# A change to a kernel

A Trainium2 kernel in raw Bass. Each change is traced through the code before it is run; then its result is given, and at the end why.

## The inputs

The reference program's inputs, by name, type and shape:

~~~text
x: float32 [8, 256, 512]
ctx_2048: float32 [8, 256, 512]
L0_xattn_Wh: float32 [4, 128, 128]
L0_xattn_wg_w: float32 [512, 512]
L0_xattn_wo_w: float32 [512, 512]
L0_xattn_gn_gamma: float32 [512]
L0_xattn_gn_beta: float32 [512]
L0_ffn_w1: float32 [1408, 512]
L0_ffn_w2: float32 [512, 1408]
L0_ffn_w3: float32 [1408, 512]
L1_xattn_Wi: float32 [1536, 16]
L1_xattn_bi: float32 [16]
L1_xattn_Wf: float32 [1536, 16]
L1_xattn_bf: float32 [16]
L1_xattn_ln_scale: float32 [512]
L1_ffn_norm_w: float32 [512]
L1_ffn_gate_w: float32 [32, 512]
L1_ffn_w13: float32 [32, 512, 512]
L1_ffn_w2: float32 [32, 256, 512]
L1_ffn_shared_gate_w: float32 [512, 256]
L1_ffn_shared_up_w: float32 [512, 256]
L1_ffn_shared_down_w: float32 [256, 512]
~~~

## The kernel

This version passes the check below. Parts that the changes do not touch are left out, as marked.

~~~python
from contextlib import ExitStack, contextmanager
import numpy as np
import concourse.bass as bass
from concourse import mybir
ALU = mybir.AluOpType
ACT = mybir.ActivationFunctionType
AX = mybir.AxisListType
F32 = mybir.dt.float32
BF16 = mybir.dt.bfloat16
I32 = mybir.dt.int32
U32 = mybir.dt.uint32
ds = bass.ds
P = 128
B, S, D = 8, 256, 512
KD = D // P
CB = S // P
T = B * S
NT = T // P
# ... lines 19 to 32 left out
NE, TOPK, FI = 32, 4, 256
CAP = 2 * T * TOPK // NE
RT = CAP // P
KI = FI // P
ROUTES = NE * RT
class Steps:
    def __init__(self, eng, sem):
        self.eng, self.sem, self.n, self.base = eng, sem, 0, 0
    def did(self, ins):
        ins.then_inc(self.sem, 1)
        self.n += 1
    def settle(self):
        self.eng.wait_ge(self.sem, self.base + self.n)
    def then(self, ins):
        self.did(ins)
        self.settle()
    @contextmanager
    def loop(self, lo, hi, per):
        before = self.n
        with self.eng.Fori(lo, hi) as i:
            self.base, self.n = (i - lo) * per + before, 0
            yield i
            assert self.n == per, f"{self.sem}: {self.n} steps in a round"
        self.base, self.n = 0, before + (hi - lo) * per
def shape_constants():
# ... lines 58 to 67 left out
    ident = np.eye(P, dtype=np.float32)
    future = np.where(r[:, None] <= r[None, :], 0.0, MASKED).astype(np.float32)
    before = (r[:, None] < r[None, :]).astype(np.float32)
# ... lines 71 to 76 left out
def program(nc, a, out, upto=99):
    with ExitStack() as top:
        held = [ExitStack(), []]
        def sem(name):
            held[1].append(held[0].enter_context(nc.semaphore(name)))
            return held[1][-1]
# ... lines 83 to 85 left out
                def _(pool):
                    nums = sorted(s.num for s in held[1])
                    runs = [n for n in nums if n - 1 not in nums]
                    for lo in runs:
                        hi = next(n for n in range(lo, 257) if n not in nums)
                        pool.sem_clear(range(lo, hi))
            held[0].close()
            held[:] = [ExitStack(), []]
        def scratch_dram(name, shape, dt=F32):
            return nc.dram_tensor(name, shape, dt, kind="Internal").ap()
        def psum(st, name, shape, dt=F32):
            return st.enter_context(nc.psum_tensor(name, shape, dt))
        def sbuf(st, name, shape, dt=F32):
            return st.enter_context(nc.sbuf_tensor(name, shape, dt))
        x = sbuf(top, "x_res", [P, NT, D])
# ... lines 101 to 106 stand in the diff
            w_mean = sbuf(st, "w_mean", [P, 3])
            raw = sbuf(st, "raw", [P, KF * D])
# ... lines 109 to 122 stand in the diff
                @block.sync
                def _(sp):
                    sp.dma_start(out.rearrange("b (c p) d -> p (b c) d", p=P), x[:]).then_inc(dumped, 16)
                    sp.wait_ge(dumped, 16)
        held[0].close()
class Norm:
# ... lines 129 to 136 left out
    def stats(self, steps, sources, eps):
# ... lines 138 to 144 left out
        self.nc.vector.tensor_scalar(self.ve[:, 0:len(sources)], self.mv[:, 0:len(sources), 1], eps, None,
                                     ALU.add).then_inc(self.var_ready, 1)
    def power(self, pool, powers, n, lanes):
        pool.wait_ge(self.var_ready, n)
        self.nc.gpsimd.tensor_tensor(self.rstd[:, 0:lanes], self.ve[:, 0:lanes],
                                     powers[:, 0:1].to_broadcast([P, lanes]), ALU.pow).then_inc(self.rstd_ready, 1)
def retention(nc, st, sem, sbuf, psum, a, x, x_rows, ctx_rows, ident, powers, tern, w_mean, raw, upto):
# ... lines 152 to 162 left out
    def load_raw(eng, j):
        src = a[f"L0_ffn_{names[j]}"].rearrange("(j p) d -> p j d", p=P)
        eng.dma_start(raw[:].rearrange("p (j d) -> p j d", j=src.shape[1]), src).then_inc(raw_in, 16)
    def abs_sum(act, j):
        act.wait_ge(raw_in, 16 * (j + 1))
        nc.scalar.activation(tern[names[j]][:], raw[:], ACT.Abs, accum_out=rsum[:, j:j + 1]).then_inc(abs_done, 1)
# ... lines 169 to 177 left out
    with ExitStack() as sa:
# ... lines 179 to 187 left out
        xt = sbuf(sa, "xt", [P, KD, S])
# ... lines 189 to 195 left out
        fill_done, dve_step = sem("fill_done"), sem("r_dve_step")
        setup_ps, setup_sb = sem("setup_ps"), sem("setup_sb")
        xn_ready, xt_ps, ct_ps, xt_sb, ct_sb = (sem(n) for n in ("xn_ready", "xt_ps", "ct_ps", "xt_sb", "ct_sb"))
        q_ps, v_ps, w_ps, q_sb, v_sb, w_sb = (sem(n) for n in ("q_ps", "v_ps", "w_ps", "q_sb", "v_sb", "w_sb"))
        scored, a_ready, ctx_used = sem("scored"), sem("a_ready"), sem("ctx_used")
        block = sa.enter_context(nc.Block())
        @block.sync
        def _(sp):
            sp.dma_start(x[:, 0:CB, :], x_rows[:, 0:CB, :]).then_inc(x_in[0], 16)
            sp.dma_start(ident[:], a["consts"][:, C_ID:C_ID + P]).then_inc(ident_in, 16)
# ... lines 206 to 220 left out
        def _(pool):
            steps = Steps(pool, pool_step)
            nc.gpsimd.memset(zeros[:], 0.0).then_inc(fill_done, 1)
            nc.gpsimd.memset(powers[:, 0:1], -0.5).then_inc(fill_done, 1)
            nc.gpsimd.memset(powers[:, 1:2], -1.0).then_inc(fill_done, 1)
            nc.gpsimd.memset(ones[:], 1.0).then_inc(fill_done, 1)
            pool.wait_ge(fill_done, 4)
            norm.power(pool, powers, 1, CB)
            with pool.Fori(0, B - 1) as b:
                norm.power(pool, powers, b + 2, CB)
            ternary(pool, steps, 0)
# ... lines 232 to 289 left out
        def _(pe):
# ... lines 291 to 304 left out
            def turn(dst, src, done):
                for k in range(KD):
                    last = nc.tensor.transpose(dst[:, k * P:(k + 1) * P], src[:, k * P:(k + 1) * P], ident[:])
                last.then_inc(done, 1)
# ... lines 309 to 354 left out
    with ExitStack() as sb_:
# ... lines 356 to 364 left out
        wo_in, dve_step = sem("wo_in"), sem("gn_dve_step")
        o_ps, y_ready, y_ps, y_scaled, z_ready, p_ps, x_added = (
            sem(n) for n in ("o_ps", "y_ready", "y_ps", "y_scaled", "z_ready", "p_ps", "x_added"))
        block = sb_.enter_context(nc.Block())
        @block.sync
        def _(sp):
            sp.dma_start(wo[:], a["L0_xattn_wo_w"].rearrange("(k p) n -> p k n", p=P)).then_inc(wo_in, 16)
            sp.dma_start(gam[:], a["L0_xattn_gn_gamma"].rearrange("(k p) -> p k", p=P),
                         allow_slow_non_contiguous=True).then_inc(wo_in, 16)
            sp.dma_start(bet[:], a["L0_xattn_gn_beta"].rearrange("(k p) -> p k", p=P),
                         allow_slow_non_contiguous=True).then_inc(wo_in, 16)
            load_raw(sp, 1)
            sp.wait_ge(pool_step, 2 * ROUND_STEPS)
            load_raw(sp, 2)
        @block.gpsimd
        def _(pool):
            steps = Steps(pool, pool_step)
            steps.n = ROUND_STEPS
            norm.power(pool, powers, 1, CB)
            norm.power(pool, powers, 2, CB)
            ternary(pool, steps, 1)
            with pool.Fori(2, B) as b:
                norm.power(pool, powers, b + 1, CB)
            ternary(pool, steps, 2)
# ... lines 389 to 441 left out
        def _(dve):
            steps = Steps(dve, dve_step)
            def normalise(b):
# ... lines 445 to 447 left out
                for c in range(CB):
                    nc.vector.tensor_scalar(y[:, c, :], o_bank[c][:], norm.mv[:, c, 0:1], norm.rstd[:, c:c + 1],
                                            ALU.subtract, ALU.mult).then_inc(y_ready, 1)
            def gate(b):
                for c in range(CB):
                    dve.wait_ge(y_scaled, 2 * b + c + 1)
                    z = zt[:, c, :].rearrange("p (k n) -> p k n", n=P)
                    nc.vector.tensor_tensor(z, z, wt[:, :, ds(S * b + c * P, P)], ALU.mult).then_inc(z_ready, 1)
            def residual(b):
                for c in range(CB):
                    dve.wait_ge(p_ps, 2 * b + c + 1)
                    nc.vector.tensor_tensor(x[:, ds(CB * b + c, 1), :], x[:, ds(CB * b + c, 1), :], p_bank[c][:],
                                            ALU.add).then_inc(x_added, 1)
            normalise(0)
            with steps.loop(0, B - 1, 4) as b:
                gate(b)
                normalise(b + 1)
# ... lines 465 to 471 stand in the diff
    identb = sbuf(st, "identb", [P, P], BF16)
    xn = sbuf(st, "f_xn", [P, D])
    big = sbuf(st, "f_big", [P, 1])
    deq = sbuf(st, "f_deq", [P, 2])
# ... lines 476 to 494 left out
    dve_step, act_step = sem("f_dve_step"), sem("f_act_step")
# ... lines 496 to 502 left out
    for src, dst in (("w1", w1t), ("w3", w3t)):
        for k in range(KD):
            for j0 in range(0, KF, KA):
                n = min(KA, KF - j0)
                jobs.append(([tern[src][:, (j0 + j) * D + k * P:(j0 + j) * D + (k + 1) * P] for j in range(n)],
                             dst[:, k, j0 * P:(j0 + n) * P].rearrange("p (j n) -> p j n", n=P)))
    for f0 in range(0, KF, 2):
# ... lines 510 to 518 stand in the diff
    @block.tensor
    def _(pe):
        pe.wait_ge(idb_ready, 1)
        for n, (pieces, _) in enumerate(jobs):
# ... lines 523 to 534 left out
        def up(t, first=False):
            pe.wait_ge(xqt_sb, t + 1)
            for bank, wgt, done, freed in ((g_bank, w1t, g_ps, sil_ready), (u_bank, w3t, u_ps, u_used)):
                if not first:
                    pe.wait_ge(freed, t)
                for n in range(3):
                    lo, hi = 512 * n, min(512 * n + 512, F0)
                    for k in range(KD):
                        last = nc.tensor.matmul(bank[:, n, 0:hi - lo], xqt[:, k, :], wgt[:, k, lo:hi],
                                                start=k == 0, stop=k == KD - 1)
                last.then_inc(done, 1)
        def down(t):
            pe.wait_ge(hq_ready, t + 1)
            for k in range(KF):
                last = nc.tensor.transpose(tab[:, k, :] if k < KA else tbb[:, k - KA, :], hq[:, k * P:(k + 1) * P], identb[:])
                if k == KA - 1:
                    last.then_inc(hta_ps, 1)
            last.then_inc(htb_ps, 1)
            pe.wait_ge(hta_sb, t + 1)
            pe.wait_ge(htb_sb, t + 1)
            for k in range(KF):
                last = nc.tensor.matmul(ta[:], hqt[:, k, :], w2t[:, k, :], start=k == 0, stop=k == KF - 1)
            last.then_inc(o_ps, 1)
        turn_x(0)
        up(0, first=True)
# ... lines 560 to 573 left out
    def _(act):
        for n, (pieces, dst) in enumerate(jobs):
            if n % 2:
                act.wait_ge(wt_ps, n + 1)
                nc.scalar.copy(dst, (tab, tbb)[n % 2][:, 0:len(pieces), :]).then_inc(wt_sb[n % 2], 1)
        def copy_x(t):
            act.wait_ge(xqt_ps, t + 1)
            nc.scalar.copy(xqt[:], tbb[:, 0:KD, :]).then_inc(xqt_sb, 1)
# ... lines 582 to 587 left out
        def copy_h(t):
            act.wait_ge(hta_ps, t + 1)
            nc.scalar.copy(hqt[:, 0:KA, :], tab[:, 0:KA, :]).then_inc(hta_sb, 1)
            act.wait_ge(htb_ps, t + 1)
            nc.scalar.copy(hqt[:, KA:KF, :], tbb[:, 0:KF - KA, :]).then_inc(htb_sb, 1)
# ... lines 593 to 605 left out
    def _(dve):
        steps = Steps(dve, dve_step)
        nc.vector.tensor_copy(identb[:], ident[:]).then_inc(idb_ready, 1)
# ... lines 609 to 660 left out
def mlstm(nc, st, sem, sbuf, psum, scratch_dram, a, x, ctx_rows, ident, powers, upto):
# ... lines 662 to 669 left out
    with ExitStack() as sa:
# ... lines 671 to 681 left out
        stored = [sem(f"m_stored{u}") for u in range(2)]
        dve_step, xn_ready, xt_ps, ct_ps, xt_sb, ct_sb, g_ps, g_sb = (
            sem("m_" + n) for n in ("dve_step", "xn_ready", "xt_ps", "ct_ps", "xt_sb", "ct_sb", "g_ps", "g_sb"))
        block = sa.enter_context(nc.Block())
        @block.sync
        def _(sp):
# ... lines 688 to 695 left out
            def store(b, u):
                sp.wait_ge(xt_sb, 2 * b + 2)
                sp.dma_start(qt_d[ds(b, 1)].rearrange("b p n -> p (b n)"),
                             qt[:, u].rearrange("p k n -> p (k n)")).then_inc(stored[u], 16)
                sp.wait_ge(ct_sb, 2 * b + 2)
                sp.dma_start(kt_d[ds(b, 1)].rearrange("b p n -> p (b n)"),
                             kt[:, u].rearrange("p k n -> p (k n)")).then_inc(stored[u], 16)
                sp.wait_ge(g_sb, b + 1)
                for k in range(2):
                    sp.dma_start(gate_d[k, ds(b, 1)].rearrange("b h s -> (b h) s"),
                                 gts[k * NH:(k + 1) * NH, u, :]).then_inc(stored[u], 16)
# ... lines 707 to 716 left out
        def _(pool):
            with pool.Fori(0, B) as b:
                norm.power(pool, powers, b + 1, CB)
# ... lines 720 to 800 left out
    with ExitStack() as sg:
# ... lines 802 to 804 left out
        i_in, soft_ready, fl_in, dve_step, act_step, g_ready, fl_ready, t_ps, t_sb, negm_ready, negm_out = (
            sem("d_" + n) for n in ("i_in", "soft_ready", "fl_in", "dve_step", "act_step", "g_ready", "fl_ready",
                                    "t_ps", "t_sb", "negm_ready", "negm_out"))
        block = sg.enter_context(nc.Block())
        @block.sync
        def _(sp):
            sp.dma_start(fg[:], gate_d[1].rearrange("b h s -> (b h) s")).then_inc(i_in, 16)
            sp.dma_start(ig[:], gate_d[0].rearrange("b h s -> (b h) s")).then_inc(i_in, 16)
            sp.wait_ge(negm_ready, 1)
            sp.dma_start(negm_d, negm[:]).then_inc(negm_out, 16)
            sp.wait_ge(negm_out, 16)
        @block.scalar
        def _(act):
            steps = Steps(act, act_step)
            act.wait_ge(i_in, 32)
            steps.then(nc.scalar.activation(soft[:], fg[:], ACT.Abs))
            steps.then(nc.scalar.activation(soft[:], soft[:], ACT.Exp, scale=-1.0))
            nc.scalar.activation(soft[:], soft[:], ACT.Ln, bias=1.0).then_inc(soft_ready, 1)
            act.wait_ge(fl_in, 1)
            nc.scalar.activation(fl[:], fl[:], ACT.Exp, scale=-1.0).then_inc(fl_ready, 1)
# ... lines 825 to 840 left out
        def _(pe):
            for n, (src, ready) in enumerate(((g, g_ready), (fl, fl_ready))):
                pe.wait_ge(ready, 1)
                for c in range(CB):
                    last = nc.tensor.transpose(tg[:, (2 * n + c) * P:(2 * n + c + 1) * P], src[:, c * P:(c + 1) * P], ident[:])
                last.then_inc(t_ps, 1)
    GR = 2 * NG
    with ExitStack() as sh:
# ... lines 849 to 867 left out
        cst_in = sem("h_cst_in")
# ... lines 869 to 874 left out
        block = sh.enter_context(nc.Block())
# ... lines 876 to 901 left out
        def _(pool):
# ... lines 903 to 930 left out
            pool.sem_inc(x_added, OPEN_X)
# ... lines 932 to 938 left out
        def _(act):
# ... lines 940 to 948 left out
            def take(i, k):
# ... lines 950 to 953 left out
                nc.scalar.copy(hr[:, u, :, HG * g4:HG * (g4 + 1), :], pvb[par][:]).then_inc(h_sb, 1)
# ... lines 955 to 957 left out
            act.sem_inc(d_ready, OPEN_D)
            act.sem_inc(h_sb, OPEN_H)
# ... lines 960 to 971 left out
        def _(pe):
# ... lines 973 to 992 left out
            pe.sem_inc(pv_ps, OPEN_PV)
# ... lines 994 to 1002 left out
        def _(dve):
            steps = Steps(dve, dve_step)
            dve.wait_ge(cst_in, 32)
            def weigh(i, k):
# ... lines 1007 to 1010 left out
                nc.vector.scalar_tensor_tensor(cm[:, par], qk[:, :, 0:3 * P], float(DH) ** -0.5,
                                               dm[:, par].rearrange("p j c n -> p j (c n)"),
                                               ALU.mult, ALU.mult).then_inc(c_ready, 1)
            def divide(b, u, i):
# ... lines 1015 to 1020 left out
                nc.vector.tensor_tensor(hb[:], hr[:, u, :, :, 0:DH], nrm[:].unsqueeze(3).to_broadcast([P, CB, NH, DH]),
                                        ALU.mult).then_inc(h_read, 1)
                dve.wait_ge(h_read, OPEN_R + b + 1)
                steps.then(nc.vector.tensor_reduce(mu[:], hb[:], AX.X, ALU.add))
                nc.vector.tensor_scalar(mu[:], mu[:], 1.0 / DH, None, ALU.mult).then_inc(hc_in, 1)
            def variance(b):
                dve.wait_ge(sq_ready, b + 1)
                steps.then(nc.vector.tensor_reduce(var[:], sq[:], AX.X, ALU.add))
                nc.vector.tensor_scalar(var[:], var[:], 1.0 / DH, M_EPS, ALU.mult, ALU.add).then_inc(var_ready, 1)
            dve.sem_inc(c_ready, OPEN_C)
            dve.sem_inc(h_read, OPEN_R)
            with steps.loop(0, B // 2, 12) as i:
                for k in range(GR):
                    weigh(i, k)
                    if k == NG + 1:
                        divide(2 * i, 0, i)
                    if k == NG + 3:
# ... lines 1038 to 1050 stand in the diff
    w13_in = [sem(f"w13_in{u}") for u in range(2)]
    w2_in = [sem(f"w2_in{u}") for u in range(2)]
    def load_w13(eng, e, u):
        eng.dma_start(w13[:, u], a["L1_ffn_w13"][ds(e, 1)].rearrange("e (k p) f -> p (e k) f", p=P)).then_inc(w13_in[u], 16)
    def load_w2(eng, e, u):
        eng.dma_start(w2[:, u], a["L1_ffn_w2"][ds(e, 1)].rearrange("e (k p) f -> p (e k) f", p=P)).then_inc(w2_in[u], 16)
    with ExitStack() as sa:
        nw = sbuf(sa, "norm_w", [P, D])
        gw = sbuf(sa, "gate_w", [NE, D])
        gwt = sbuf(sa, "gate_wt", [P, KD, NE])
        sg = sbuf(sa, "sh_gate", [P, KD, FI])
# ... lines 1062 to 1071 left out
        av = sbuf(sa, "e_av", [P, KI, S])
# ... lines 1073 to 1078 left out
        (e_in, w_in, gwt_ps, gwt_sb, dve_step, xl_ready, base_ready, ms_ready, me_ready, rr_ready, r_ready, r_free,
         r_ps, rt_sb, l_ps, l_sb, g_ps, u_ps, sil_ready, av_ready, d_ps, added) = (
            sem("e_" + n) for n in ("in", "w_in", "gwt_ps", "gwt_sb", "dve_step", "xl_ready", "base_ready", "ms_ready",
# ... lines 1082 to 1085 left out
        block = sa.enter_context(nc.Block())
        @block.sync
        def _(sp):
# ... lines 1089 to 1097 left out
            sp.sem_inc(r_free, OPEN)
            with sp.Fori(0, B // 2) as i:
                for u in range(2):
                    b = 2 * i + u
                    sp.wait_ge(r_ready, b + 1)
                    sp.dma_start(r_d[ds(S * b, S), :].rearrange("(c p) d -> p c d", p=P), r[:, u]).then_inc(r_out[u], 16)
                    sp.wait_ge(r_out[u], 16 * i + 16)
                    sp.sem_inc(r_free, 1)
        @block.gpsimd
        def _(pool):
            pool.sem_inc(base_ready, OPEN)
            with pool.Fori(0, B) as b:
                norm.power(pool, powers, b + 1, CB)
                pool.wait_ge(me_ready, b + 1)
                nc.gpsimd.tensor_tensor(rr[:], me[:], powers[:, 0:1].to_broadcast([P, CB]), ALU.pow).then_inc(rr_ready, 1)
                pool.wait_ge(xl_ready, b + 1)
                xb = x[:, ds(CB * b, CB), :]
                nc.gpsimd.tensor_tensor(xb, xb, xl[:], ALU.add).then_inc(base_ready, 1)
        @block.vector
        def _(dve):
            steps = Steps(dve, dve_step)
            dve.sem_inc(av_ready, OPEN)
            dve.wait_ge(gwt_ps, 1)
            nc.vector.tensor_copy(gwt[:], lbank[:, 0:KD * NE].rearrange("p (k n) -> p k n", n=NE)).then_inc(gwt_sb, 1)
            dve.wait_ge(e_in, 32)
            def prepare(b, u):
# ... lines 1124 to 1131 left out
                nc.vector.tensor_scalar(me[:], ms[:], 1.0 / D, M_EPS, ALU.mult, ALU.add).then_inc(me_ready, 1)
# ... lines 1133 to 1138 left out
            def finish(b):
                dve.wait_ge(l_ps, b + 1)
                nc.vector.tensor_copy(logits[:, ds(CB * b, CB), :],
                                      lbank[:, 0:CB * NE].rearrange("p (c n) -> p c n", n=NE)).then_inc(l_sb, 1)
# ... lines 1143 to 1145 left out
                nc.vector.tensor_tensor(av[:], gsil[:], ubank[:], ALU.mult).then_inc(av_ready, 1)
# ... lines 1147 to 1153 left out
            dve.sem_inc(added, 1)
            dve.sem_inc(l_sb, 1)
# ... lines 1156 to 1163 left out
        def _(act):
# ... lines 1165 to 1169 left out
            def silu(b):
# ... lines 1171 to 1175 left out
                act.wait_ge(av_ready, OPEN + b)
                nc.scalar.activation(gsil[:], gbank[:], ACT.Silu).then_inc(sil_ready, 1)
# ... lines 1178 to 1183 left out
        def _(pe):
# ... lines 1185 to 1188 left out
            pe.sem_inc(r_ps, OPEN)
            pe.sem_inc(d_ps, OPEN)
            pe.wait_ge(gwt_sb, 1)
            pe.wait_ge(w_in, 48)
            def batch(b, u):
# ... lines 1194 to 1211 left out
                pe.wait_ge(av_ready, OPEN + b + 1)
# ... lines 1213 to 1221 left out
    with ExitStack() as sr:
# ... lines 1223 to 1234 left out
        offs = sbuf(sr, "rt_offs", [P, NT, NE])
        pos = sbuf(sr, "rt_pos", [P, NT, NE])
        prod = sbuf(sr, "rt_prod", [P, TOPK, NT, NE])
        pk = sbuf(sr, "rt_pk", [P, NT, TOPK])
        pi = sbuf(sr, "rt_pi", [P, NT, TOPK], I32)
        li = sbuf(sr, "rt_li", [P, NT, TOPK], I32)
        bi = sbuf(sr, "rt_bi", [P, NT, TOPK], I32)
        lo = sbuf(sr, "rt_lo", [P, NT * TOPK])
        hi = sbuf(sr, "rt_hi", [P, NT * TOPK])
        inb = sbuf(sr, "rt_inb", [P, NT * TOPK])
        sf = sbuf(sr, "rt_sf", [P, NT * TOPK])
        ohlo = sbuf(sr, "rt_ohlo", [P, 2, TOPK, P])
        ohhi = sbuf(sr, "rt_ohhi", [P, 2, TOPK, P])
# ... lines 1248 to 1257 stand in the diff
        def _(sp):
            sp.dma_start(cst[:], a["consts"][:, C_BEF:C_ALL]).then_inc(cst_in, 16)
        @block.gpsimd
        def _(pool):
            nc.gpsimd.memset(onesb[:], 1.0).then_inc(fills, 1)
            nc.gpsimd.memset(zerob[:], 0.0).then_inc(fills, 1)
        @block.scalar
        def _(act):
            act.wait_ge(ex_in, 1)
            nc.scalar.activation(ex[:], ex[:], ACT.Exp).then_inc(ex_ready, 1)
        @block.tensor
        def _(pe):
            pe.sem_inc(hot_used, 2)
            pe.wait_ge(fills, 2)
            nc.tensor.matmul(tab[:], zerob[:], zerob[:], start=True, stop=False, skip_group_check=True)
# ... lines 1273 to 1278 stand in the diff
                    for k in range(TOPK):
                        last = nc.tensor.matmul(tab[:], ohlo[:, u, k, :], ohhi[:, u, k, :], start=False, stop=False,
                                                skip_group_check=True)
                    last.then_inc(hot_used, 1)
        @block.vector
        def _(dve):
            steps = Steps(dve, dve_step)
            dve.wait_ge(cst_in, 16)
            nc.vector.tensor_copy(beforeb[:], bef).then_inc(mask_ready, 1)
            for t in range(NT):
                steps.did(nc.vector.max(m8[:, t, :], logits[:, t, :]))
# ... lines 1290 to 1292 left out
            nc.vector.tensor_tensor(ex[:], m8[:, :, 0:TOPK], m8[:, :, 0:1].to_broadcast([P, NT, TOPK]),
                                    ALU.subtract).then_inc(ex_in, 1)
            steps.settle()
            steps.then(nc.vector.tensor_copy(ef[:], i8[:, :, 0:TOPK]))
            for k in range(TOPK):
                steps.did(nc.vector.tensor_tensor(oh[:, k], iota[:, 0:NE].unsqueeze(1).to_broadcast([P, NT, NE]),
                                                  ef[:, :, k:k + 1].to_broadcast([P, NT, NE]), ALU.is_equal))
            steps.settle()
            steps.then(nc.vector.tensor_tensor(mask[:], oh[:, 0], oh[:, 1], ALU.add))
            steps.then(nc.vector.tensor_tensor(mask[:], mask[:], oh[:, 2], ALU.add))
            nc.vector.tensor_tensor(maskb[:].rearrange("p (t n) -> p t n", n=NE), mask[:], oh[:, 3], ALU.add).then_inc(mask_ready, 1)
            steps.then(nc.vector.memset(offs[:, 0, :], 0.0))
            dve.wait_ge(ex_ready, 1)
            steps.then(nc.vector.tensor_reduce(es[:], ex[:], AX.X, ALU.add))
            steps.then(nc.vector.reciprocal(es[:], es[:]))
            steps.did(nc.vector.tensor_tensor(wk[:], ex[:], es[:].unsqueeze(2).to_broadcast([P, NT, TOPK]), ALU.mult))
# ... lines 1309 to 1314 stand in the diff
            steps.settle()
            for k in range(TOPK):
                steps.did(nc.vector.tensor_reduce(pk[:, :, k], prod[:, k], AX.X, ALU.add))
            steps.settle()
            flat = lambda v: v[:].rearrange("p t k -> p (t k)")
            steps.did(nc.vector.tensor_copy(pi[:], pk[:]))
            steps.did(nc.vector.tensor_scalar(sf[:], flat(pk), float(CAP - 1), None, ALU.min))
            steps.then(nc.vector.tensor_scalar(inb[:], flat(pk), float(CAP), None, ALU.is_lt))
            steps.did(nc.vector.tensor_scalar(li[:], pi[:], P - 1, None, ALU.bitwise_and))
            steps.then(nc.vector.tensor_scalar(bi[:], pi[:], P.bit_length() - 1, None, ALU.arith_shift_right))
# ... lines 1325 to 1327 left out
            steps.then(nc.vector.scalar_tensor_tensor(hi[:], flat(ef), float(RT), hi[:], ALU.mult, ALU.add))
            steps.then(nc.vector.scalar_tensor_tensor(hi[:], hi[:], 1.0, inb[:], ALU.add, ALU.mult))
            steps.then(nc.vector.tensor_scalar(hi[:], hi[:], -1.0, None, ALU.add))
            with dve.Fori(0, NT // 2) as i:
                for u in range(2):
                    t = 2 * i + u
                    dve.wait_ge(hot_used, t + 1)
                    for k in range(TOPK):
                        c = ds(TOPK * t + k, 1)
                        nc.vector.tensor_scalar(ohlo[:, u, k, :], iota, lo[:, c], None, ALU.is_equal)
# ... lines 1338 to 1499 stand in the diff
        y = sbuf(sc, "c_y", [P, 2, D])
        got = [sem(f"c_got{u}") for u in range(2)]
        y_out = [sem(f"c_out{u}") for u in range(2)]
        sx_ready, dve_step, y_ready, y_free = (sem("c_" + n) for n in ("sx_ready", "dve_step", "y_ready", "y_free"))
        out_rows = out.rearrange("b (c p) d -> p (b c) d", p=P)
        block = sc.enter_context(nc.Block())
        @block.gpsimd
        def _(pool):
            with pool.Fori(0, NT // 2) as i:
                for u in range(2):
                    t = 2 * i + u
                    pool.wait_ge(y_ready, t + 1)
                    nc.gpsimd.tensor_copy(sx[u][:], slot[:, ds(TOPK * t, TOPK)]).then_inc(sx_ready, 1)
                    pool.wait_ge(sx_ready, t + 1)
                    nc.gpsimd.tensor_tensor(carry[:, u:u + 1], powers[:, 0:1], powers[:, 0:1], ALU.mult)
                    for k in range(TOPK):
                        nc.gpsimd.indirect_dma_start(
                            out=rows[u][:, k, :], out_offset=None, in_=eo_d,
                            in_offset=bass.IndirectOffsetOnAxis(ap=sx[u][:, k:k + 1], axis=0),
                            bounds_check=NE * CAP - 1, oob_is_err=False).then_inc(got[u], 16)
        @block.vector
        def _(dve):
            steps = Steps(dve, dve_step)
            dve.sem_inc(y_ready, 2)
            with steps.loop(0, NT // 2, 2 * (TOPK - 1)) as i:
                for u in range(2):
                    t = 2 * i + u
                    dve.wait_ge(got[u], 16 * TOPK * (i + 1))
                    dve.wait_ge(y_free, t + 1)
                    for k in range(TOPK):
                        ins = nc.vector.scalar_tensor_tensor(
# ... lines 1531 to 1537 left out
        def _(sp):
            sp.sem_inc(y_free, 2)
            with sp.Fori(0, NT // 2) as i:
                for u in range(2):
                    t = 2 * i + u
                    sp.wait_ge(y_ready, 2 + t + 1)
                    sp.dma_start(out_rows[:, ds(t, 1), :].rearrange("p o d -> p (o d)"), y[:, u]).then_inc(y_out[u], 16)
                    sp.wait_ge(y_out[u], 16 * i + 16)
                    sp.sem_inc(y_free, 1)
# ... lines 1547 to 1562 left out
~~~

## The check

Each version is built for the chip and then run in the instruction-level simulator with its race detector on. The run must end, and the outputs must be finite and agree with the reference within bounds. A version can fail by a data race, a semaphore race, a deadlock, NaN or inf, wrong values, a read of memory that it has not written, or a refusal by the build. The simulator fills memory that was never written with NaN and refuses most reads of bytes that still belong to an earlier tile.

## Change 1, to the kernel above

~~~diff
--- before.py
+++ after.py
@@ -101,6 +101,7 @@
         ident = sbuf(top, "ident", [P, P])
         powers = sbuf(top, "powers", [P, 2])
         x_rows = a["x"].rearrange("b (c p) d -> p (b c) d", p=P)
+        eo_d = scratch_dram("eo_d", [NE * CAP, D])
         ctx_rows = a["ctx_2048"].rearrange("b (c p) d -> p (b c) d", p=P)
         with ExitStack() as st:
             tern = {n: sbuf(st, f"tern_{n}", [P, KF * D], BF16) for n in ("w1", "w3", "w2")}
@@ -109,14 +110,14 @@
             with ExitStack() as sr:
                 retention(nc, sr, sem, sbuf, psum, a, x, x_rows, ctx_rows, ident, powers, tern, w_mean, raw, upto)
             if upto >= 2:
-                bit_ffn(nc, st, sem, sbuf, psum, x, ident, powers, tern, w_mean)
+                bit_ffn(nc, st, sem, sbuf, psum, eo_d, x, ident, powers, tern, w_mean)
         clear_semaphores()
         if upto >= 3:
             with ExitStack() as st:
                 mlstm(nc, st, sem, sbuf, psum, scratch_dram, a, x, ctx_rows, ident, powers, upto)
         if upto >= 4:
             with ExitStack() as st:
-                experts(nc, st, sem, sbuf, psum, scratch_dram, a, x, ident, powers, out)
+                experts(nc, st, sem, sbuf, psum, scratch_dram, eo_d, a, x, ident, powers, out)
         else:
             dumped = sem("dumped")
             with nc.Block() as block:
@@ -465,7 +466,7 @@
                 residual(b)
             gate(B - 1)
             residual(B - 1)
-def bit_ffn(nc, st, sem, sbuf, psum, x, ident, powers, tern, w_mean):
+def bit_ffn(nc, st, sem, sbuf, psum, eo_d, x, ident, powers, tern, w_mean):
     w1t = sbuf(st, "w1t", [P, KD, F0], BF16)
     w3t = sbuf(st, "w3t", [P, KD, F0], BF16)
     w2t = sbuf(st, "w2t", [P, KF, D], BF16)
@@ -510,9 +511,21 @@
         n = min(2, KF - f0)
         jobs.append(([tern["w2"][:, m * F0 + (f0 + j) * P:m * F0 + (f0 + j + 1) * P] for j in range(n) for m in range(KD)],
                      w2t[:, f0:f0 + n, :].rearrange("p f (m n) -> p (f m) n", n=P)))
+    zero_row = sbuf(st, "f_zero_row", [P, D])
+    zero_ready, zeroed = sem("f_zero_ready"), sem("f_zeroed")
+    FILLS = 8
     block = st.enter_context(nc.Block())
+    @block.sync
+    def _(sp):
+        sp.wait_ge(zero_ready, 1)
+        per = NE * CAP // FILLS
+        with sp.Fori(0, FILLS) as n:
+            sp.dma_start(eo_d[ds(n * per, per), :].rearrange("(p q) d -> p q d", p=P),
+                         zero_row[:].unsqueeze(1).to_broadcast([P, per // P, D])).then_inc(zeroed, 16)
+            sp.wait_ge(zeroed, 16 * n + 16)
     @block.gpsimd
     def _(pool):
+        nc.gpsimd.memset(zero_row[:], 0.0).then_inc(zero_ready, 1)
         norm.power(pool, powers, 1, 1)
         with pool.Fori(1, NT) as t:
             norm.power(pool, powers, t + 1, 1)
@@ -1038,13 +1051,15 @@
                         variance(2 * i)
                 divide(2 * i + 1, 1, i)
                 variance(2 * i + 1)
-def experts(nc, st, sem, sbuf, psum, scratch_dram, a, x, ident, powers, out):
+def experts(nc, st, sem, sbuf, psum, scratch_dram, eo_d, a, x, ident, powers, out):
     r_d = scratch_dram("r_d", [T, D])
-    eo_d = scratch_dram("eo_d", [NE * CAP, D])
     logits = sbuf(st, "logits", [P, NT, NE])
     route = sbuf(st, "route", [P, ROUTES], I32)
     slot = sbuf(st, "slot", [P, NT * TOPK], I32)
     wk = sbuf(st, "wk", [P, NT, TOPK])
+    unit_tile = sbuf(st, "unit_tile", [P, ROUTES + 2], I32)
+    unit_ends = sbuf(st, "unit_ends", [P, NE], I32)
+    rounds = sbuf(st, "rounds", [P, 1], I32)
     carry = sbuf(st, "carry", [P, 2])
     w13 = sbuf(st, "w13", [P, 2, KD, 2 * FI])
     w2 = sbuf(st, "w2", [P, 2, KI, D])
@@ -1248,10 +1263,19 @@
         rank_bank = psum(sr, "rt_rank", [P, 512])
         cnt_bank = psum(sr, "rt_cnt", [P, 512])
         tab = psum(sr, "rt_tab", [P, P])
+        tile_bank = psum(sr, "rt_tile", [P, P])
+        tiles = sbuf(sr, "rt_tiles", [P, NE])
+        tiles_i = sbuf(sr, "rt_tiles_i", [P, NE], I32)
+        ends = sbuf(sr, "rt_ends", [P, NE])
+        past = sbuf(sr, "rt_past", [P, NE])
+        unit = sbuf(sr, "rt_unit", [P, 1])
+        utile = sbuf(sr, "rt_utile", [P, 1])
+        utile_w = sbuf(sr, "rt_utile_w", [P, P])
+        fill = sbuf(sr, "rt_fill", [P, 2])
         bef, iota, tok = cst[:, 0:P], cst[:, P:2 * P], cst[:, 2 * P:2 * P + NT]
-        cst_in, dve_step, step2, ex_in, ex_ready, mask_ready, ranked, hot_ready, hot_used, tab_ps = (
+        cst_in, dve_step, step2, ex_in, ex_ready, mask_ready, ranked, hot_ready, hot_used, tile_ps = (
             sem("rt_" + n) for n in ("cst_in", "dve_step", "step2", "ex_in", "ex_ready", "mask_ready", "ranked",
-                                     "hot_ready", "hot_used", "tab_ps"))
+                                     "hot_ready", "hot_used", "tile_ps"))
         fills = sem("rt_fills")
         block = sr.enter_context(nc.Block())
         @block.sync
@@ -1273,6 +1297,8 @@
             pe.wait_ge(mask_ready, 2)
             nc.tensor.matmul(rank_bank[:], beforeb[:], maskb[:], start=True, stop=True)
             nc.tensor.matmul(cnt_bank[:], onesb[:], maskb[:], start=True, stop=True).then_inc(ranked, 1)
+            pe.wait_ge(mask_ready, 3)
+            nc.tensor.matmul(tile_bank[:], utile_w[:], ident[:], start=True, stop=True).then_inc(tile_ps, 1)
             with pe.Fori(0, NT // 2) as i:
                 for u in range(2):
                     pe.wait_ge(hot_ready, 2 * i + u + 1)
@@ -1309,6 +1335,24 @@
             dve.wait_ge(ranked, 1)
             for t in range(NT - 1):
                 steps.then(nc.vector.tensor_tensor(offs[:, t + 1, :], offs[:, t, :], cnt_bank[:, t * NE:(t + 1) * NE], ALU.add))
+            steps.then(nc.vector.tensor_tensor(tiles[:], offs[:, NT - 1, :], cnt_bank[:, (NT - 1) * NE:NT * NE], ALU.add))
+            steps.then(nc.vector.tensor_scalar(tiles[:], tiles[:], float(CAP), 1.0, ALU.min, ALU.max))
+            steps.then(nc.vector.tensor_copy(tiles_i[:], tiles[:]))
+            steps.then(nc.vector.tensor_scalar(tiles_i[:], tiles_i[:], P - 1, None, ALU.add))
+            steps.then(nc.vector.tensor_scalar(tiles_i[:], tiles_i[:], P.bit_length() - 1, None, ALU.arith_shift_right))
+            steps.then(nc.vector.tensor_copy(tiles[:], tiles_i[:]))
+            steps.did(nc.vector.tensor_scalar(unit[:], tok[:, 0:1], float(T), None, ALU.add))
+            steps.then(nc.vector.tensor_tensor_scan(ends[:], tiles[:], offs[:, 0, :], 0.0, ALU.add, ALU.add))
+            steps.did(nc.vector.tensor_copy(unit_ends[:], ends[:]))
+            steps.did(nc.vector.tensor_scalar(past[:], ends[:], unit[:], None, ALU.is_le))
+            steps.then(nc.vector.tensor_scalar(tiles[:], tiles[:], -1.0, float(RT), ALU.mult, ALU.add))
+            steps.did(nc.vector.tensor_scalar(rounds[:], unit_ends[:, NE - 1:NE], 1, None, ALU.add))
+            steps.then(nc.vector.tensor_tensor(past[:], past[:], tiles[:], ALU.mult))
+            steps.did(nc.vector.tensor_scalar(rounds[:], rounds[:], 1, None, ALU.arith_shift_right))
+            steps.then(nc.vector.tensor_reduce(utile[:], past[:], AX.X, ALU.add))
+            steps.then(nc.vector.tensor_scalar(utile[:], utile[:], unit[:], float(ROUTES - 1), ALU.add, ALU.min))
+            nc.vector.tensor_copy(utile_w[:], utile[:].to_broadcast([P, P])).then_inc(mask_ready, 1)
+            steps.did(nc.vector.memset(fill[:], float(ROUTES - 1)))
             steps.then(nc.vector.tensor_tensor(pos[:], offs[:], rank_bank[:].rearrange("p (t n) -> p t n", n=NE), ALU.add))
             for k in range(TOPK):
                 steps.did(nc.vector.tensor_tensor(prod[:, k], oh[:, k], pos[:], ALU.mult))
@@ -1338,162 +1382,138 @@
                         last = nc.vector.tensor_scalar(ohhi[:, u, k, :], iota, hi[:, c], tok[:, ds(t, 1)],
                                                        ALU.is_equal, ALU.mult)
                     last.then_inc(hot_ready, 1)
+            dve.wait_ge(tile_ps, 1)
+            steps.did(nc.vector.tensor_copy(unit_tile[:, 0:ROUTES], tile_bank[:]))
+            steps.did(nc.vector.tensor_copy(unit_tile[:, ROUTES:], fill[:]))
             dve.wait_ge(hot_used, 2 + NT)
             steps.then(nc.vector.tensor_scalar(route[:], tab[:], float(T), None, ALU.add))
     with ExitStack() as se:
-        ix = [sbuf(se, f"x_ix{u}", [P, RT], I32) for u in range(2)]
-        xg = [sbuf(se, f"x_g{u}", [P, RT, D]) for u in range(2)]
-        xt = sbuf(se, "x_t", [P, KD, CAP])
-        gs = sbuf(se, "x_gs", [P, KI, CAP])
-        av = sbuf(se, "x_av", [P, KI, CAP])
-        eo = sbuf(se, "x_eo", [P, 2, RT, D])
-        abank = [psum(se, f"x_a{j}", [P, CAP]) for j in range(4)]
-        bbank = [psum(se, f"x_b{j}", [P, CAP]) for j in range(4)]
-        got = [sem(f"x_got{u}") for u in range(2)]
-        eo_out = [sem(f"x_out{u}") for u in range(2)]
-        (fills, ix_ready, xt_ps, xt_a, xt_d, gu_ps, gs_ready, av_ready, eo_ps, eo_a, eo_d_, eo_free) = (
-            sem("x_" + n) for n in ("fills", "ix_ready", "xt_ps", "xt_a", "xt_d", "gu_ps", "gs_ready", "av_ready",
-                                    "eo_ps", "eo_a", "eo_d", "eo_free"))
-        O2, O4, O8 = 2, 4, 8
+        ix = [sbuf(se, f"x_ix{s}", [P, 1], I32) for s in range(2)]
+        xg = [sbuf(se, f"x_g{s}", [P, D]) for s in range(2)]
+        xt = [sbuf(se, f"x_t{s}", [P, KD, P]) for s in range(2)]
+        gs = [sbuf(se, f"x_gs{s}", [P, FI]) for s in range(2)]
+        av = [sbuf(se, f"x_av{s}", [P, FI]) for s in range(2)]
+        avt = [sbuf(se, f"x_avt{s}", [P, KI, P]) for s in range(2)]
+        eo = [sbuf(se, f"x_eo{s}", [P, D]) for s in range(2)]
+        xbank = [psum(se, f"x_xb{s}", [P, D]) for s in range(2)]
+        hbank = [psum(se, f"x_h{s}", [P, 2 * FI]) for s in range(2)]
+        abank = [psum(se, f"x_ab{s}", [P, FI]) for s in range(2)]
+        obank = [psum(se, f"x_o{s}", [P, D]) for s in range(2)]
+        got = [sem(f"x_got{s}") for s in range(2)]
+        eo_out = [sem(f"x_out{s}") for s in range(2)]
+        fills, ix_ready, w_ready, xt_ps, xt_sb, h_ps, gs_ready, av_ready, at_ps, at_sb, eo_ps, eo_sb = (
+            sem("x_" + n) for n in ("fills", "ix_ready", "w_ready", "xt_ps", "xt_sb", "h_ps", "gs_ready", "av_ready",
+                                    "at_ps", "at_sb", "eo_ps", "eo_sb"))
         block = se.enter_context(nc.Block())
+        def count(eng):
+            return eng.value_load(rounds[0:1, 0:1], min_val=1, max_val=ROUTES // 2)
+        def tile_of(eng, j):
+            return eng.value_load(unit_tile[0:1, ds(j, 1)], min_val=0, max_val=ROUTES - 1)
         @block.gpsimd
         def _(pool):
-            for u in range(2):
-                nc.gpsimd.memset(xg[u][:], 0.0).then_inc(fills, 1)
+            for s in range(2):
+                nc.gpsimd.memset(xg[s][:], 0.0).then_inc(fills, 1)
             pool.wait_ge(fills, 2)
-            with pool.Fori(0, NE // 2) as i:
-                for u in range(2):
-                    e = 2 * i + u
-                    pool.wait_ge(xt_ps, O8 + 4 * (e - 2) + 4)
-                    nc.gpsimd.tensor_copy(ix[u][:], route[:, ds(RT * e, RT)]).then_inc(ix_ready, 1)
-                    pool.wait_ge(ix_ready, e + 1)
-                    nc.gpsimd.tensor_tensor(carry[:, u:u + 1], powers[:, 0:1], powers[:, 0:1], ALU.mult)
-                    for q in range(RT):
-                        nc.gpsimd.indirect_dma_start(
-                            out=xg[u][:, q, :], out_offset=None, in_=r_d,
-                            in_offset=bass.IndirectOffsetOnAxis(ap=ix[u][:, q:q + 1], axis=0),
-                            bounds_check=T - 1, oob_is_err=False).then_inc(got[u], 16)
+            n = count(pool)
+            with pool.Fori(0, n + 1) as i:
+                for s in range(2):
+                    j = 2 * i + s
+                    nc.gpsimd.tensor_copy(ix[s][:], route[:, ds(tile_of(pool, j), 1)]).then_inc(ix_ready, 1)
+                    pool.wait_ge(ix_ready, j + 1)
+                    pool.wait_ge(xt_ps, j)
+                    nc.gpsimd.tensor_tensor(carry[:, s:s + 1], powers[:, 0:1], powers[:, 0:1], ALU.mult)
+                    nc.gpsimd.indirect_dma_start(
+                        out=xg[s][:], out_offset=None, in_=r_d,
+                        in_offset=bass.IndirectOffsetOnAxis(ap=ix[s][:], axis=0),
+                        bounds_check=T - 1, oob_is_err=False).then_inc(got[s], 16)
         @block.sync
         def _(sp):
-            sp.sem_inc(eo_free, O2)
-            def store(i, u):
-                e = 2 * i + u
-                sp.wait_ge(eo_a, O2 + 2 * e + 2)
-                sp.wait_ge(eo_d_, O2 + 2 * e + 2)
-                sp.dma_start(eo_d[ds(CAP * e, CAP), :].rearrange("(q p) d -> p q d", p=P), eo[:, u]).then_inc(eo_out[u], 16)
-            def stored(i, u):
-                sp.wait_ge(eo_out[u], 16 * i + 16)
-                sp.sem_inc(eo_free, 1)
+            def arrived(i, u):
+                sp.wait_ge(w13_in[u], 16 * i + 16)
+                sp.wait_ge(w2_in[u], 16 * i + 16)
+                sp.sem_inc(w_ready, 1)
+            arrived(0, 0)
             with sp.Fori(0, NE // 2 - 1) as i:
                 for u in range(2):
                     e = 2 * i + u
-                    sp.wait_ge(gu_ps, 4 * e + 4)
+                    arrived(i + u, 1 - u)
+                    sp.wait_ge(eo_ps, sp.value_load(unit_ends[0:1, ds(e, 1)], min_val=0, max_val=ROUTES))
                     load_w13(sp, e + 2, u)
-                    sp.wait_ge(eo_ps, O4 + 4 * e + 4)
                     load_w2(sp, e + 2, u)
-                    store(i, u)
-                    stored(i, u)
-            for u in range(2):
-                store(NE // 2 - 1, u)
-                stored(NE // 2 - 1, u)
+            arrived(NE // 2 - 1, 1)
         @block.tensor
         def _(pe):
-            def turn(i, u):
-                pe.wait_ge(got[u], 16 * RT * (i + 1))
+            def turn(i, s):
+                pe.wait_ge(got[s], 16 * i + 16)
                 for k in range(KD):
-                    for q in range(RT):
-                        last = nc.tensor.transpose(abank[k][:, q * P:(q + 1) * P], xg[u][:, q, k * P:(k + 1) * P], ident[:])
-                    last.then_inc(xt_ps, 1)
-            def up(i, u):
-                e = 2 * i + u
-                pe.wait_ge(w13_in[u], 16 * i + 16)
-                pe.wait_ge(xt_a, 2 * e + 2)
-                pe.wait_ge(xt_d, 2 * e + 2)
-                for j in range(4):
-                    f = (j % 2) * KI + j // 2
-                    pe.wait_ge((eo_a, eo_d_)[j % 2], O2 + 2 * e - 2 + j // 2 + 1)
-                    for k in range(KD):
-                        last = nc.tensor.matmul(bbank[j][:], w13[:, u, k, f * P:(f + 1) * P], xt[:, k, :],
-                                                start=k == 0, stop=k == KD - 1)
-                    last.then_inc(gu_ps, 1)
-            def down(i, u):
-                e = 2 * i + u
-                pe.wait_ge(w2_in[u], 16 * i + 16)
-                pe.wait_ge(av_ready, O2 + 2 * e + 2)
-                for q in range(RT):
-                    for f in range(KI):
-                        last = nc.tensor.matmul(bbank[q][:], av[:, f, q * P:(q + 1) * P], w2[:, u, f, :],
-                                                start=f == 0, stop=f == KI - 1)
-                    last.then_inc(eo_ps, 1)
-            pe.sem_inc(xt_ps, O8)
-            pe.sem_inc(eo_ps, O4)
+                    last = nc.tensor.transpose(xbank[s][:, k * P:(k + 1) * P], xg[s][:, k * P:(k + 1) * P], ident[:])
+                last.then_inc(xt_ps, 1)
+            def up(i, s):
+                e = tile_of(pe, 2 * i + s) // RT
+                pe.wait_ge(w_ready, e + 1)
+                pe.wait_ge(xt_sb, 2 * i + s + 1)
+                for k in range(KD):
+                    last = nc.tensor.matmul(hbank[s][:], xt[s][:, k, :], w13[:, ds(e % 2, 1), k, :],
+                                            start=k == 0, stop=k == KD - 1)
+                last.then_inc(h_ps, 1)
+                return e % 2
+            def turn_act(i, s):
+                pe.wait_ge(av_ready, 2 * i + s + 1)
+                for f in range(KI):
+                    last = nc.tensor.transpose(abank[s][:, f * P:(f + 1) * P], av[s][:, f * P:(f + 1) * P], ident[:])
+                last.then_inc(at_ps, 1)
+            def down(i, s, half):
+                pe.wait_ge(at_sb, 2 * i + s + 1)
+                pe.wait_ge(eo_sb, 2 * i + s)
+                for f in range(KI):
+                    last = nc.tensor.matmul(obank[s][:], avt[s][:, f, :], w2[:, ds(half, 1), f, :],
+                                            start=f == 0, stop=f == KI - 1)
+                last.then_inc(eo_ps, 1)
             pe.wait_ge(fills, 2)
             turn(0, 0)
-            with pe.Fori(0, NE // 2 - 1) as i:
-                up(i, 0)
-                turn(i, 1)
-                down(i, 0)
-                up(i, 1)
-                turn(i + 1, 0)
-                down(i, 1)
-            i = NE // 2 - 1
-            up(i, 0)
-            turn(i, 1)
-            down(i, 0)
-            up(i, 1)
-            down(i, 1)
+            turn(0, 1)
+            n = count(pe)
+            with pe.Fori(0, n) as i:
+                half = [up(i, 0), up(i, 1)]
+                for s in range(2):
+                    turn_act(i, s)
+                    turn(i + 1, s)
+                    down(i, s, half[s])
         @block.scalar
         def _(act):
-            def turned(e):
-                for n in range(2):
-                    act.wait_ge(xt_ps, O8 + 4 * e + 2 * n + 1)
-                    nc.scalar.copy(xt[:, 2 * n, :], abank[2 * n][:]).then_inc(xt_a, 1)
-            def expert(i, u, final=False):
-                e = 2 * i + u
-                for f in range(KI):
-                    act.wait_ge(gu_ps, 4 * e + 2 * f + 1)
-                    act.wait_ge(av_ready, 2 * e + f + 1)
-                    nc.scalar.activation(gs[:, f, :], bbank[2 * f][:], ACT.Silu).then_inc(gs_ready, 1)
-                if not final:
-                    turned(e + 1)
-                act.wait_ge(eo_free, e + 1)
-                for n in range(2):
-                    act.wait_ge(eo_ps, O4 + 4 * e + 2 * n + 1)
-                    nc.scalar.copy(eo[:, u, 2 * n, :], bbank[2 * n][:]).then_inc(eo_a, 1)
-            act.sem_inc(eo_a, O2)
-            turned(0)
-            with act.Fori(0, NE // 2 - 1) as i:
-                expert(i, 0)
-                expert(i, 1)
-            expert(NE // 2 - 1, 0)
-            expert(NE // 2 - 1, 1, final=True)
+            def turned(i, s):
+                act.wait_ge(xt_ps, 2 * i + s + 1)
+                nc.scalar.copy(xt[s][:], xbank[s][:].rearrange("p (k n) -> p k n", n=P)).then_inc(xt_sb, 1)
+            turned(0, 0)
+            turned(0, 1)
+            n = count(act)
+            with act.Fori(0, n) as i:
+                for s in range(2):
+                    act.wait_ge(h_ps, 2 * i + s + 1)
+                    act.wait_ge(av_ready, 2 * i + s)
+                    nc.scalar.activation(gs[s][:], hbank[s][:, 0:FI], ACT.Silu).then_inc(gs_ready, 1)
+                for s in range(2):
+                    turned(i + 1, s)
+                    act.wait_ge(eo_ps, 2 * i + s + 1)
+                    act.wait_ge(eo_out[s], 16 * i)
+                    nc.scalar.copy(eo[s][:], obank[s][:]).then_inc(eo_sb, 1)
+                    act.wait_ge(eo_sb, 2 * i + s + 1)
+                    act.dma_start(eo_d[ds(P * tile_of(act, 2 * i + s), P), :], eo[s][:]).then_inc(eo_out[s], 16)
+            for s in range(2):
+                act.wait_ge(eo_out[s], 16 * n)
+                nc.scalar.copy(eo[s][:, 0:1], xt[s][:, 0, 0:1])
         @block.vector
         def _(dve):
-            def turned(e):
-                for n in range(2):
-                    dve.wait_ge(xt_ps, O8 + 4 * e + 2 * n + 2)
-                    nc.vector.tensor_copy(xt[:, 2 * n + 1, :], abank[2 * n + 1][:]).then_inc(xt_d, 1)
-            def expert(i, u, final=False):
-                e = 2 * i + u
-                for f in range(KI):
-                    dve.wait_ge(gu_ps, 4 * e + 2 * f + 2)
-                    dve.wait_ge(gs_ready, 2 * e + f + 1)
-                    dve.wait_ge(eo_ps, O4 + 4 * e)
-                    nc.vector.tensor_tensor(av[:, f, :], gs[:, f, :], bbank[2 * f + 1][:], ALU.mult).then_inc(av_ready, 1)
-                if not final:
-                    turned(e + 1)
-                dve.wait_ge(eo_free, e + 1)
-                for n in range(2):
-                    dve.wait_ge(eo_ps, O4 + 4 * e + 2 * n + 2)
-                    nc.vector.tensor_copy(eo[:, u, 2 * n + 1, :], bbank[2 * n + 1][:]).then_inc(eo_d_, 1)
-            dve.sem_inc(eo_d_, O2)
-            dve.sem_inc(av_ready, O2)
-            turned(0)
-            with dve.Fori(0, NE // 2 - 1) as i:
-                expert(i, 0)
-                expert(i, 1)
-            expert(NE // 2 - 1, 0)
-            expert(NE // 2 - 1, 1, final=True)
+            n = count(dve)
+            with dve.Fori(0, n) as i:
+                for s in range(2):
+                    dve.wait_ge(gs_ready, 2 * i + s + 1)
+                    dve.wait_ge(at_ps, 2 * i + s)
+                    nc.vector.tensor_tensor(av[s][:], gs[s][:], hbank[s][:, FI:2 * FI], ALU.mult).then_inc(av_ready, 1)
+                for s in range(2):
+                    dve.wait_ge(at_ps, 2 * i + s + 1)
+                    dve.wait_ge(eo_ps, 2 * i + s)
+                    nc.vector.tensor_copy(avt[s][:], abank[s][:].rearrange("p (f n) -> p f n", n=P)).then_inc(at_sb, 1)
     with ExitStack() as sc:
         sx = [sbuf(sc, f"c_sx{u}", [P, TOPK], I32) for u in range(2)]
         rows = [sbuf(sc, f"c_rows{u}", [P, TOPK, D]) for u in range(2)]
~~~

### Trace

1. The hunks in order.
 - `program`: `eo_d` is created early and passed to `bit_ffn` and `experts`.
 - `bit_ffn`: adds `zero_row` (2 KiB per partition), sems `zero_ready` and `zeroed`, an SP block that fills `eo_d`, and a Pool memset.
 - `experts` head: adds `unit_tile` [P,130], `unit_ends`, `rounds`.
 - Routing: adds PSUM `tile_bank` and small SBUF tiles; `tab_ps` becomes `tile_ps`; one PE matmul; a DVE chain; two DVE copies into `unit_tile`.
 - Expert block: rewritten from 32 fixed experts to a runtime count of 128-row units, with `xbank`, `hbank`, `abank`, `obank` in pairs.

2. Sizes: CAP = 512, RT = 4, ROUTES = 128, NT = 16. The fill has `per` = 2048, so source and destination are both [128,16,512], and eight trips cover 16384 rows. SP waits `zero_ready` 1 first and `zeroed` 16n+16 on every trip, so the DRAM writes land before the block ends. `zero_row` has only the Pool memset as writer. SBUF growth is small.

3. Routing arithmetic. `tiles` = total count, clamped to 1..512, plus 127, shifted by 7: 1..4. Each step that reads the previous one follows a `then`. The scan adds `tiles` and `offs[:, 0, :]`, which the memset made zero, so `ends` is a running sum. `unit` is `tok[:, 0:1]` + T; the definition of `tok` is left out, but `route = tab + T` with T as the out-of-range mark fits token − T, giving unit = p.

4. For unit u in expert e, the sum of (4 − tiles) over finished experts plus u is 4e + (u − ends[e−1]), the right tile. Past the total, the value is at least 128 and clamps to 127. The matmul `utile_w.T @ ident` gives `utile[n]` in column n of every row, which is what `unit_tile[0:1, j]` needs. Columns 128 and 129 come from `fill`.

5. Do unsettled DVE steps race? `did(past)` reads `ends` after the scan settles; `did(rounds)` reads `unit_ends` after the next `then`; the shift of `rounds` comes after another `then`. The two `unit_tile` copies are `did`, and the final `steps.then` on `route` waits on the whole count. This closes. `mask_ready` reaches 3 only from DVE, after `ranked`, and PE asks for 2 and then 3, so no cycle appears.

6. `tile_bank` has `start=True`. If it lay in the bank of `tab`, would it destroy the table? The Trainium skill (PSUM) says such a matmul clears written bits over the bank, not data. `tab` holds zeros then, and the next `tab` matmul covers all of it, so overwriting equals adding. Sharing would still be a collision risk: DVE reads `tile_bank` after `tile_ps` while PE may still write `tab`. `abank[0]` and `abank[1]`, 1 KiB each, carry the same question. Nothing printed shows two PSUM tensors packed into one bank; with one bank each the expert block uses exactly 8. The raw allocator's rounding is not shown, so this stays a residual risk.

7. Pool trips. Gather j waits `xt_ps` ≥ j, meaning turns 0..j−1 have finished. j = 0: passes. j = 2: turn 1 finished, so `xg[0]` is free. The copy into `ix[0]` for j = 2 follows the j = 1 wait on `xt_ps` ≥ 1, and turn 0 waited `got[0]` ≥ 16, so gather 0 no longer reads `ix[0]`. Last, j = 2n+1 waits 2n+1, met by `turn(n, 0)`. PE takes both final gathers with `got[s]` ≥ 16n+16. Unfilled rows are zero or stale but finite, from the memset.

8. One middle round i.
 - PE `up(i,0)`, `up(i,1)` need `xt_sb` 2i+1 and 2i+2. ACT runs silu 0, then silu 1 after `av_ready` ≥ 2i+1. DVE product 1 waits `at_ps` ≥ 2i+1, met by `turn_act(i,0)`, which needs product 0 only.
 - `turn(i+1,0)` then runs; ACT's `turned(i+1,0)` waits for it before waiting `eo_ps` 2i+1.
 - `down(i,0)` needs `at_sb` 2i+1 and `eo_sb` 2i, both available. `down(i,1)` needs `eo_sb` 2i+1, which ACT raises after `down(i,0)`.
 No cycle is left.

9. Reuse. `hbank[s]`: the previous `turn_act` waited for the product that read it. `xbank[s]`: `up(i,s)` waited for `xt_sb`. `xt[s]`: `xt_ps` of the next turn follows `up` on PE, where MATMULs complete in program order. `abank[s]`: `down` waited `at_sb`. `avt[s]`: `eo_ps` ≥ 2i+s covers the previous down. `av[s]`: `at_ps` ≥ 2i+s. `gs[s]`: `av_ready` ≥ 2i+s. `obank[s]`: `eo_sb` ≥ 2i+s. `eo[s]`: `eo_out[s]` ≥ 16i. All close.

10. Weights. SP marks expert 0, then before waiting `unit_ends[e]` it always marks e+1, so a round that straddles e and e+1 can run. Expert e+2 is loaded into half u only after `eo_ps` ≥ `unit_ends[e]`, when every up and down of e is done. Every expert has at least one unit, so a round spans at most two experts. The last mark makes `w_ready` 32. The initial loads are left out; the waits keep the old 16·i+16 scheme.

11. Operands. `w13[:, ds(e % 2, 1), k, :]` is [P,1,512] against an output [P,512]: equal free sizes, one bank. All fp32 PSUM writes are 4-byte, and Pool touches no PSUM. Rounds cannot exceed 48, since the tiles sum to at most 96, inside `max_val` 64.

12. Odd total: the spare unit goes to tile 127. It is a duplicate of the preceding store only if expert 31 has four tiles; then two ACT stores to the same `eo_d` rows, on `eo_out[0]` and `eo_out[1]`, would have no wait between them. That needs more than 384 tokens against a mean of 256 together with an odd total. Otherwise tile 127 is unused and its finite rows are never a combine slot.

13. Tail: ACT waits `eo_out[s]` ≥ 16n, so the stores land before the combine. Its copy reads `xt[s]` after waits on `eo_sb` of later ACT copies; the ScalarE queue is strict FIFO, so this appears ordered.

14. No certain fault was found. Possible ones are a PSUM bank shared by half-size tensors and the data-dependent double store to tile 127. The riskiest new access is the reload of a weight half, closed by `sp.wait_ge(eo_ps, sp.value_load(unit_ends...))`. A pass is forecast.

Verdict before the run: it passes the check (chance of passing: 73 in 100).

### Result

The version passed the check.

## Why change 1 passed

A near version deadlocked:

~~~text
DeadlockException: Deadlock detected!
simulate(): machine quiescent with 6 timeline(s) still parked — deadlock:
  Core 0: PE waits for SP, SP waits for PE.
  The program has branches, so an instruction said to be still to come may never run.
  Core 0: PE is stuck at I-4313 (RegisterAlu, just before kernel.py:1443): x_w_ready (Sem162) is 1 and must be >= 2. SP I-4146 (EventSemaphore, just before kernel.py:1426) adds 1 on each pass of its loop, and SP is stuck in that loop at I-4918; 3 more instructions would add to it.
[cut]
~~~

From that version to this one (the hunks that bear on the fault; 7 others are left out):

~~~diff
--- before.py
+++ after.py
@@ -1420,12 +1433,12 @@
                 sp.wait_ge(w2_in[u], 16 * i + 16)
                 sp.sem_inc(w_ready, 1)
+            arrived(0, 0)
             with sp.Fori(0, NE // 2 - 1) as i:
                 for u in range(2):
                     e = 2 * i + u
-                    arrived(i, u)
+                    arrived(i + u, 1 - u)
                     sp.wait_ge(eo_ps, sp.value_load(unit_ends[0:1, ds(e, 1)], min_val=0, max_val=ROUTES))
                     load_w13(sp, e + 2, u)
                     load_w2(sp, e + 2, u)
-            arrived(NE // 2 - 1, 0)
             arrived(NE // 2 - 1, 1)
         @block.tensor
~~~

The likeliest break is a round whose two units belong to different experts. PE runs `half = [up(i, 0), up(i, 1)]` before either `down`, and only `down` raises `eo_ps`. If expert e ends after the first unit, `up(i, 1)` runs `pe.wait_ge(w_ready, e + 1)` with the next expert's number, so it needs `w_ready` to reach e + 2 before PE has issued the last `down` of expert e.

The passing SP runs `arrived(0, 0)` ahead of its loop and `arrived(i + u, 1 - u)` before the `eo_ps` wait. Expert e+1 is therefore announced first, and the half it uses is not the one reloaded for e+2. The clamp `1.0, ... ALU.max` gives every expert a unit, so the two units of a round belong to one expert or to neighbours e and e+1.

The near version ran `arrived(i, u)` there. Its message has PE needing `x_w_ready` 2 with the value at 1, and SP stuck in its loop. The printed part does not name SP's wait; likely it is `eo_ps` against `unit_ends[0]`, an odd count of 1 or 3 by the code. PE then cannot issue the `down` that SP awaits.

The rule comes from the code: a wait must not need work that PE issues only after the increment the waiter withholds. The message confirms the PE–SP cycle.

The trace in hindsight. Step 10 decided it: "it always marks e+1, so a round that straddles e and e+1 can run". Recounted, the marks are 1 + 30 + 1 = 32.

Steps 3, 6 and 10 rested in part on unseen lines: the definition of `tok`, the placement of the PSUM tensors and the initial weight loads. The pass answers them for this run. The doubt of step 12, two stores to tile 127, needs an odd total and more than 384 tokens at expert 31. The code still allows it; not run on a chip.

To carry over. When a loop with data-dependent owners issues two units' first stages before either's last stage, check that the loader announces the second unit's weights before it waits for the first unit's completion, including when the owner changes mid-round.
